# A change to a kernel

A Trainium2 kernel in raw Bass. Each change is traced through the code before it is run; then its result is given, and at the end why.

## The inputs

The reference program's inputs, by name, type and shape:

~~~text
x: float32 [16, 64, 512]
ctx_1024: float32 [16, 1601, 512]
L0_xattn_Wq: float32 [512, 512]
L0_xattn_bq: float32 [512]
L0_xattn_Wkv: float32 [512, 1024]
L0_xattn_bkv: float32 [1024]
L0_xattn_Wout: float32 [512, 512]
L0_xattn_bout: float32 [512]
L0_attn_Wq: float32 [512, 512]
L0_attn_Wk: float32 [512, 512]
L0_attn_Wv: float32 [512, 512]
L0_attn_Wo: float32 [512, 512]
L0_ffn_w1: float32 [8, 2048, 512]
L0_ffn_w2: float32 [8, 512, 1024]
L0_ffn_router_w: float32 [8, 512]
~~~

## The kernel

This version passes the check below. Parts that the changes do not touch are left out, as marked.

~~~python
from contextlib import ExitStack
import concourse.bass as bass
from concourse import mybir
F32 = mybir.dt.float32
F32R = mybir.dt.float32r
U32 = mybir.dt.uint32
I32 = mybir.dt.int32
ALU = mybir.AluOpType
ACT = mybir.ActivationFunctionType
AX = mybir.AxisListType
P = 128
B, LQ, D = 16, 64, 512
LC = 1601
H, HD = 16, 32
SCALE = HD ** -0.5
LN_EPS = 1e-5
LIN_EPS = 1e-6
NT = B * LQ
TT = NT // P
DT = D // P
# ... lines 21 to 23 left out
CW = 256
CHUNKS = 6
CHUNK_W = [CW] * (CHUNKS - 1) + [LC2 - CW * (CHUNKS - 1)]
# ... lines 27 to 30 left out
BANK = 512
BLOCK = 256
SLOTS = (2 * NT + E * (BLOCK - 1)) // BLOCK
# ... lines 34 to 51 left out
UNITS, AT = plan_units()
NU = len(UNITS)
LAST_OF_CHUNK = [max(n for n, u in enumerate(UNITS) if u[1] == c) for c in range(CHUNKS)]
# ... lines 55 to 59 left out
def build(nc, x, ctx, wq, bq, wk, wv, bk, bv, wout, bout, lwq, lwk, lwv, lwo, router, w1, w2, out):
    q_parts = nc.dram_tensor("q_parts", (2, D, NT), F32, kind="Internal").ap()
    attn_t = nc.dram_tensor("attn_t", (D, NT), F32, kind="Internal").ap()
    rows_in = nc.dram_tensor("rows_in", (SLOTS * BLOCK, D), F32, kind="Internal").ap()
    rows_out = nc.dram_tensor("rows_out", (SLOTS * BLOCK, D), F32, kind="Internal").ap()
    with ExitStack() as whole:
        ident = whole.enter_context(nc.sbuf_tensor("ident", [P, P], F32))
        cross_attention(nc, ident, x, ctx, wq, bq, wk, wv, bk, bv, q_parts, attn_t, rows_in, rows_out)
        x2 = whole.enter_context(nc.sbuf_tensor("x2", [P, TT, D], F32))
        weight = whole.enter_context(nc.sbuf_tensor("weight", [P, TT, 8], F32))
        place = whole.enter_context(nc.sbuf_tensor("place", [P, 2, TT], U32))
        slot_expert = whole.enter_context(nc.sbuf_tensor("slot_expert", [1, SLOTS + 1], I32))
        slot_pairs = whole.enter_context(nc.sbuf_tensor("slot_pairs", [1, 1], I32))
        linear_attention(nc, ident, x, attn_t, wout, bout, lwq, lwk, lwv, lwo, router,
                         x2, weight, place, slot_expert, slot_pairs, rows_in)
        experts(nc, ident, x2, weight, place, slot_expert, slot_pairs, rows_in, rows_out, w1, w2, out)
def cross_attention(nc, ident, x, ctx, wq, bq, wk, wv, bk, bv, q_parts, attn_t, rows_in, rows_out):
# ... lines 77 to 211 stand in the diff
        k_t = [sb(f"k_t{i}", [P, DT, LC2]) for i in range(2)]
        v = [sb(f"v{i}", [P, JT, D]) for i in range(2)]
# ... lines 214 to 220 stand in the diff
        row_sum = sb("row_sum", [P, 2])
        row_inv = sb("row_inv", [P, 2])
# ... lines 223 to 233 stand in the diff
        zeroed = sem("zeroed")
        q_loaded = [sem("q_loaded0"), sem("q_loaded1")]
        k_hi_done, k_lo_done, v_hi_done, v_lo_done = sem("k_hi_done"), sem("k_lo_done"), sem("v_hi_done"), sem("v_lo_done")
        scores_done, max_done, neg_done, exp_done = sem("scores_done"), sem("max_done"), sem("neg_done"), sem("exp_done")
# ... lines 238 to 242 left out
        pieces = SLOTS * BLOCK * D // piece // (B - 1)
        rows_flat = rows_in.rearrange("n d -> (n d)").rearrange("(k p c) -> k p c", p=P, c=RB * P // 2)
        SC = [(c * BANK, min(BANK, LC2 - c * BANK)) for c in range(4)]
        TG = [list(range(g * 4, min(g * 4 + 4, JT))) for g in range(4)]
# ... lines 247 to 252 stand in the diff
            with engine.Fori(0, (B - 2) // 2) as i:
                batch(i * 2 + 1, 1, True)
                batch(i * 2 + 2, 0, True)
            batch(B - 1, 1, False)
# ... lines 257 to 260 left out
        def splits_at(b, p, kv):
            found = []
            for c in range(CHUNKS):
# ... lines 264 to 270 left out
        def _(sp):
            def load_ctx(b, c):
                n = CHUNKS * b + c
                if positive(n - 1):
                    sp.wait_ge(ctx_lo_done, n - 1)
                w = DT * CHUNK_W[c]
                sp.dma_start(ctx_raw[c % 2][:, 0:w], ctx[b, :, bass.ds(DT * CW * c, w)] if isinstance(b, int)
                             else ctx[bass.ds(b, 1), :, DT * CW * c:DT * CW * c + w].rearrange("a p n -> p (a n)")
                             ).then_inc(ctx_loaded[c % 2], 16)
            def load_q(b, half):
                for part in range(2):
                    for e in range(2):
                        for copy in range(2):
# ... lines 284 to 286 left out
                            sp.dma_start(q_blocks[half][row:row + HD, :, part, LQ * e:LQ * e + LQ].bitcast(F32), src
                                         ).then_inc(q_loaded[half], 16)
            def batch(b, par, kv):
                if not kv:
                    tail = rows_out[(2 * PAIRS_MIN + 3) * BLOCK:, :].rearrange("(p r) d -> p (r d)", p=P)
                    w = zeros.shape[1]
                    sp.dma_start(tail.rearrange("p (r c) -> p r c", c=w),
                                 zeros[:].unsqueeze(1).to_broadcast([P, tail.shape[1] // w, w])).then_inc(tail_zeroed, 16)
                for p in range(PAIRS):
                    if p == 1 and positive(b):
                        sp.wait_ge(o_done, PAIRS * b)
                        sp.dma_start(attn_t.rearrange("(g p) n -> p g n", p=P)[:, :, bass.ds((b - 1) * LQ, LQ)],
                                     o_t[:]).then_inc(o_stored, 16)
                    if kv:
                        for k in range(pieces * p // PAIRS, pieces * (p + 1) // PAIRS):
                            sp.dma_start(rows_flat[bass.ds(b * pieces + k, 1)].rearrange("a p c -> (a p) c"), zeros[:]
                                         ).then_inc(rows_zeroed, 16)
                        for b_of, c in splits_at(b, p, kv):
                            load_ctx(b_of, c)
# ... lines 306 to 318 stand in the diff
            sp.wait_ge(o_stored, 16 * B)
            sp.wait_ge(rows_zeroed, 16 * pieces * (B - 1))
            sp.wait_ge(tail_zeroed, 16)
        @block.gpsimd
        def _(pool):
            def split_ctx(b, c, ks):
                n = CHUNKS * b + c
                w = DT * CHUNK_W[c]
                pool.wait_ge(ctx_hi_done, n + 1)
                if positive(ks):
                    pool.wait_ge(k_lo_done, ks)
                nc.gpsimd.tensor_tensor(ctx_lo[c % 2][:, 0:w], ctx_raw[c % 2][:, 0:w],
                                        ctx_hi[c % 2][:, 0:w].bitcast(F32), ALU.subtract).then_inc(ctx_lo_done, 1)
# ... lines 332 to 340 left out
            def batch(b, par, kv):
                chunks = CHUNKS * (b + 1) + (2 if isinstance(b, int) and b == 0 else 1)
                for p in range(PAIRS):
# ... lines 344 to 348 left out
                    nc.gpsimd.tensor_tensor(v_parts[:, :, 1, :], v[par][:, :, 64 * p:64 * p + 64],
                                            v_parts[:, :, 0, :].bitcast(F32), ALU.subtract).then_inc(v_lo_done, 1)
                    for b_of, c in splits_at(b, p, kv):
                        split_ctx(b_of, c, ks)
                        chunks = chunks + 1
# ... lines 354 to 359 stand in the diff
            for par in range(2):
                pool.wait_ge(zeroed, 3 + par)
                nc.gpsimd.memset(v[par][64:128, JT - 1, :], 0.0).then_inc(zeroed, 1)
            pool.wait_ge(zeroed, 5)
            for c in range(CHUNKS + 2):
                split_ctx(c // CHUNKS, c % CHUNKS, 0)
            for p in range(2):
                split_k(0, 0, p, CHUNKS + 2)
            over_batches(pool, batch)
        @block.vector
        def _(dve):
            def split_ctx(b, c):
                n = CHUNKS * b + c
                w = DT * CHUNK_W[c]
                dve.wait_ge(ctx_loaded[c % 2], (b * (CHUNKS // 2) + c // 2 + 1) * 16)
                if positive(n - 1):
                    before, at = (b, c - 2) if c >= 2 else (b - 1, c - 2 + CHUNKS)
                    dve.wait_ge(kv_done, NU * before + LAST_OF_CHUNK[at] + 1)
                nc.vector.tensor_copy(ctx_hi[c % 2][:, 0:w], ctx_raw[c % 2][:, 0:w]).then_inc(ctx_hi_done, 1)
            def split_k(b, par, p):
                s, g = p % 2, p // 2
                if p % 2 == 0:
                    dve.wait_ge(kv_copied, NU * b + K_WHOLE[p] + 1)
# ... lines 383 to 387 left out
            def outputs(n, p):
                s, g = p % 2, p // 2
                dve.wait_ge(pv_done, n + 1)
                for part in range(2):
                    nc.vector.tensor_reduce(o_sum[:, part, :], ps_o[64 * part:64 * part + 64, 0:2].rearrange("p h c -> p c h"),
                                            AX.X, ALU.add).then_inc(o_halves, 1)
                dve.wait_ge(o_halves, (n + 1) * 2)
                for e in range(2):
                    own = slice(HD * e, HD * e + HD)
                    ins = nc.vector.scalar_tensor_tensor(
                        out=o_t[64 * s + HD * e:64 * s + HD * e + HD, g, :], in0=o_sum[own, 0, LQ * e:LQ * e + LQ],
                        scalar=bv_sb[own, p:p + 1], in1=o_sum[own, 1, LQ * e:LQ * e + LQ], op0=ALU.add, op1=ALU.add)
                ins.then_inc(o_done, 1)
            def guard(n, p):
                q = p % 2
                dve.wait_ge(scores_done, n + 1)
                nc.vector.tensor_reduce(row_max[:, q:q + 1], ps_s[:, 0:LC], AX.X, ALU.max).then_inc(max_done, 1)
                dve.wait_ge(max_done, n + 1)
                nc.vector.tensor_scalar(neg_max[:, q:q + 1], row_max[:, q:q + 1], -SCALE, None, ALU.mult
                                        ).then_inc(neg_done, 1)
            def normalise(n, p):
                q = p % 2
# ... lines 410 to 416 stand in the diff
                dve.wait_ge(pt_hi_done, n * NG + g + 1)
                nc.vector.tensor_tensor(probs_t[0:m, j:j + k, 1, :], ps_turned[g][0:m, 0:k, :],
                                        probs_t[0:m, j:j + k, 0, :].bitcast(F32), ALU.subtract).then_inc(pt_lo_done, 1)
            def batch(b, par, kv):
                for p in range(PAIRS):
# ... lines 422 to 428 left out
                    for b_of, c in splits_at(b, p, kv):
                        split_ctx(b_of, c)
# ... lines 431 to 434 left out
                    rest(n, 3)
                    if two_on and p != PAIRS - 2:
                        split_k(*two_on)
                    if one_on:
# ... lines 439 to 446 stand in the diff
            split_k(0, 0, 1)
            normalise(0, 0)
            over_batches(dve, batch)
            outputs(PAIRS * B - 1, PAIRS - 1)
        @block.scalar
        def _(act):
            def copy_unit(b, par, n):
                kind, c, which = UNITS[n]
                bank = (NU * par + n) % 2
                act.wait_ge(kv_done, NU * b + n + 1)
                if n == 0 and not (isinstance(b, int) and b < 2):
                    act.wait_ge(k_lo_done, PAIRS * (b - 1))
                    act.wait_ge(v_lo_done, PAIRS * (b - 1))
                if kind == "K":
                    w = CHUNK_W[c]
                    nc.scalar.activation(k_t[par][:, which, CW * c:CW * c + w], ps_kv[bank][:, 0:w], ACT.Identity,
                                         bias=bk_sb[:, which:which + 1]).then_inc(kv_copied, 1)
                else:
                    m = rows(which)
                    nc.scalar.copy(v[par][0:m, which, :], ps_kv[bank][0:m, :]).then_inc(kv_copied, 1)
            def copy_group(n, p, g):
# ... lines 468 to 470 left out
                    act.wait_ge(pv_done, n)
                nc.scalar.copy(probs_t[0:m, j:j + k, 0, :], ps_turned[g][0:m, 0:k, :]).then_inc(pt_hi_done, 1)
            def exponent(n, p):
                q = p % 2
# ... lines 475 to 481 stand in the diff
                if p == 0:
                    act.wait_ge(kv_copied, NU * (b + 1))
                if positive(n):
                    act.wait_ge(pv_done, n)
                nc.scalar.copy(v_parts[:, :, 0, :], v[par][:, :, 64 * p:64 * p + 64]).then_inc(v_hi_done, 1)
            def batch(b, par, kv):
                for p in range(PAIRS):
                    n = PAIRS * b + p
                    for g in range(NG):
                        copy_group(n, p, g)
                        if g == 0:
                            round_v(b, par, p)
                        if g == NG - 1 and later(b, par, p, 1):
# ... lines 495 to 503 stand in the diff
        def _(pe):
            def unit(b, par, n):
                kind, c, which = UNITS[n]
                bank = ps_kv[(NU * par + n) % 2]
                if n == 0 or UNITS[n - 1][1] != c:
                    pe.wait_ge(ctx_lo_done, CHUNKS * b + c + 1)
                total = NU * b + n
# ... lines 511 to 513 left out
                for k in range(DT):
                    hi = ctx_hi[c % 2][:, k * w:(k + 1) * w]
                    lo = ctx_lo[c % 2][:, k * w:(k + 1) * w]
# ... lines 517 to 530 left out
            def scores(b, p):
                n = PAIRS * b + p
                half = p // 4
                pe.wait_ge(k_lo_done, n + 1)
                if p % 4 == 0:
                    pe.wait_ge(q_loaded[half], 128 * (b + 1))
# ... lines 537 to 553 left out
            def turn(n, q, g):
# ... lines 555 to 565 left out
            def batch(b, par, kv):
                for p in range(PAIRS):
                    n = PAIRS * b + p
                    one_on = later(b, par, p, 1)
                    def beside(gap):
                        for u in AT[p][gap] if kv else ():
                            unit(b + 1, 1 - par, u)
                    turn(n, p % 2, 0)
                    beside(0)
                    turn(n, p % 2, 1)
                    beside(1)
                    turn(n, p % 2, 2)
                    if one_on:
                        scores(one_on[0], one_on[2])
                    turn(n, p % 2, 3)
# ... lines 581 to 588 stand in the diff
                     x2, weight, place, slot_expert, slot_pairs, rows_in):
    with ExitStack() as mem:
        def sb(name, shape, dt=F32):
            return mem.enter_context(nc.sbuf_tensor(name, shape, dt))
        def sem(name):
            return mem.enter_context(nc.semaphore(name))
        xs = sb("xs2", [P, TT, D])
        o_t = sb("o_t2", [P, DT, NT])
        xn = sb("xn2", [P, TT, D])
        xn_t = sb("xn_t2", [P, DT, NT])
# ... lines 599 to 601 left out
        stats = sb("stats2", [P, TT, 6])
        mean_var = sb("mean_var2", [P, TT, 2])
        std = sb("std2", [P, TT])
        rstd = sb("rstd2", [P, TT])
        q_t = sb("lq_t", [P, DT, NT])
# ... lines 607 to 625 left out
        before = sb("before", [P, P])
# ... lines 627 to 642 left out
        def norm_rows(eng, t, source_ready, source, sems):
            stats_done, aggr_done, var_done, std_done, rstd_done, xn_done = sems
            if t < TT:
                source_ready(t)
                nc.vector.bn_stats(stats[:, t, :], source[:, t, :]).then_inc(stats_done, 1)
                eng.wait_ge(stats_done, t + 1)
                nc.vector.bn_aggr(mean_var[:, t, :], stats[:, t, :]).then_inc(aggr_done, 1)
                eng.wait_ge(aggr_done, t + 1)
                nc.vector.tensor_scalar(std[:, t:t + 1], mean_var[:, t, 1:2], LN_EPS, None, ALU.add).then_inc(var_done, 1)
            if t >= 1:
                r = t - 1
                eng.wait_ge(std_done, r + 1)
                nc.vector.reciprocal(rstd[:, r:r + 1], std[:, r:r + 1]).then_inc(rstd_done, 1)
                eng.wait_ge(rstd_done, r + 1)
                nc.vector.tensor_scalar(xn[:, r, :], source[:, r, :], mean_var[:, r, 0:1], rstd[:, r:r + 1],
                                        ALU.subtract, ALU.mult).then_inc(xn_done, 1)
        with ExitStack() as stage:
            def sem(name):
                return stage.enter_context(nc.semaphore("c1_" + name))
            o_loaded = [sem(f"o_loaded{i}") for i in range(4)]
            x_loaded = [sem(f"x_loaded{i}") for i in range(4)]
            bias_loaded = sem("bias_loaded")
# ... lines 665 to 667 left out
            norm_sems = [sem(n) for n in ("stats", "aggr", "var", "std", "rstd", "xn")]
            turned, xnt_done = sem("turned"), sem("xnt_done")
            block = stage.enter_context(nc.Block())
            @block.sync
            def _(sp):
                sp.dma_start(w_sb["wout"][:], wout.rearrange("(t p) n -> p t n", p=P)).then_inc(w_loaded["wout"], 16)
                for i in range(4):
                    part = slice(i * NT // 4, (i + 1) * NT // 4)
                    sp.dma_start(o_t[:, :, part], attn_t.rearrange("(g p) n -> p g n", p=P)[:, :, part]
                                 ).then_inc(o_loaded[i], 16)
                    if i == 0:
                        sp.dma_start(bout_sb[:], bout).then_inc(bias_loaded, 16)
                    sp.dma_start(xs[:, 2 * i:2 * i + 2, :], x.rearrange("(t p) d -> p t d", p=P)[:, 2 * i:2 * i + 2, :]
                                 ).then_inc(x_loaded[i], 16)
                for name, w in (("lwq", lwq), ("lwk", lwk), ("lwv", lwv), ("lwo", lwo)):
                    sp.dma_start(w_sb[name][:], w.rearrange("(t p) n -> p t n", p=P)).then_inc(w_loaded[name], 16)
                sp.dma_start(router_sb[:], router.rearrange("p (t e) -> p t e", t=DT)).then_inc(router_loaded, 16)
                for name in ("lwq", "lwk", "lwv", "lwo"):
                    sp.wait_ge(w_loaded[name], 16)
                sp.wait_ge(router_loaded, 16)
            @block.scalar
            def _(act):
                for t in range(TT + 1):
                    if t < TT:
                        act.wait_ge(norm_sems[2], t + 1)
                        nc.scalar.activation(std[:, t:t + 1], std[:, t:t + 1], ACT.Sqrt).then_inc(norm_sems[3], 1)
                    if t >= 1:
                        act.wait_ge(turned, t)
                        nc.scalar.copy(xn_t[:, :, (t - 1) * P:t * P],
                                       ps[2 + (t - 1) % 2][:].rearrange("p (k c) -> p k c", k=DT)).then_inc(xnt_done, 1)
            @block.vector
            def _(dve):
                def add_bias(t):
                    dve.wait_ge(x_loaded[t // 2], 16)
                    nc.vector.tensor_tensor(xs[:, t, :], xs[:, t, :], bout_sb[:], ALU.add).then_inc(x_biased, 1)
                def ready(t):
                    if t + 2 < TT:
                        add_bias(t + 2)
                    dve.wait_ge(proj_done, t + 1)
                    dve.wait_ge(x_biased, t + 1)
                    nc.vector.tensor_tensor(x2[:, t, :], ps[t % 2][:], xs[:, t, :], ALU.add).then_inc(x_added, 1)
                    dve.wait_ge(x_added, t + 1)
                dve.wait_ge(bias_loaded, 16)
                for t in range(2):
                    add_bias(t)
                for t in range(TT + 1):
                    norm_rows(dve, t, ready, x2, norm_sems)
            @block.tensor
            def _(pe):
                pe.wait_ge(w_loaded["wout"], 16)
                for t in range(TT + 2):
# ... lines 719 to 726 left out
                    if t >= 2:
                        r = t - 2
                        pe.wait_ge(norm_sems[5], r + 1)
                        if r >= 2:
                            pe.wait_ge(xnt_done, r - 1)
# ... lines 732 to 734 left out
                        last.then_inc(turned, 1)
        with ExitStack() as stage:
            def sem(name):
                return stage.enter_context(nc.semaphore("c2_" + name))
# ... lines 739 to 744 left out
            norm_sems = [sem(n) for n in ("stats", "aggr", "var", "std", "rstd", "xn")]
            turned, xnt_done = sem("turned"), sem("xnt_done")
            block = stage.enter_context(nc.Block())
# ... lines 748 to 758 left out
            def _(pe):
                for n in range(NF):
                    if n >= 4:
                        pe.wait_ge(mapped, n - 3)
                    for k in range(DT):
                        if n < TT:
                            g, half = n // 2, n % 2
# ... lines 766 to 771 left out
                for t in range(TT + TURN):
# ... lines 773 to 809 left out
                    if 0 <= r < TT:
                        pe.wait_ge(att_done, r + 1)
                        if r - (TURN - ATT_T) >= 1:
                            pe.wait_ge(xnt_done, r - (TURN - ATT_T))
# ... lines 814 to 829 left out
                    if 0 <= r < TT:
                        pe.wait_ge(norm_sems[5], r + 1)
                        pe.wait_ge(att_copied, min(TT, r + 1 + TURN - ATT_T))
                        if r >= 1:
                            pe.wait_ge(xnt_done, r)
# ... lines 835 to 837 left out
                        last.then_inc(turned, 1)
            @block.vector
            def _(dve):
                for i in range(2):
                    nc.vector.memset(v_two[i][:], 0.0).then_inc(zero_done, 1)
                for buf in (same_head, head_of, ones_two):
                    nc.vector.memset(buf[:], 0.0).then_inc(zero_done, 1)
# ... lines 845 to 851 left out
                for n in range(NF + 1):
# ... lines 853 to 857 left out
                    if n >= 1:
                        r = n - 1
                        dve.wait_ge(expo_done, r + 1)
                        nc.vector.scalar_tensor_tensor(out=mapped_to(r), in0=ps_map[r % 4], scalar=0.0,
                                                       in1=expo[r % 2][:], op0=ALU.max, op1=ALU.add).then_inc(mapped, 1)
# ... lines 863 to 901 left out
            def _(act):
# ... lines 903 to 934 left out
            def _(pool):
                nc.gpsimd.iota(lane[:], pattern=[[1, E]], base=0, channel_multiplier=0,
                               allow_small_or_imprecise_dtypes=True)
        with ExitStack() as stage:
            def sem(name):
                return stage.enter_context(nc.semaphore("c3_" + name))
# ... lines 941 to 945 left out
            block = stage.enter_context(nc.Block())
            @block.tensor
            def _(pe):
                for t in range(TT):
                    for k in range(DT):
                        last = nc.tensor.matmul(ps[2][:, t * E:(t + 1) * E], xn_t[:, k, t * P:(t + 1) * P],
                                                router_sb[:, k, :], start=(k == 0), stop=(k == DT - 1))
                last.then_inc(gated, 1)
                pe.wait_ge(consts, 3)
                pe.wait_ge(chosen_done, 1)
                picks = chosen[:].rearrange("p t e -> p (t e)")
                nc.tensor.matmul(ps[0][:, 0:TT * E], before[:], picks, start=True, stop=True)
                nc.tensor.matmul(ps[1][:, 0:TT * E], all_ones[:], picks, start=True, stop=True).then_inc(ranked, 1)
            @block.vector
            def _(dve):
# ... lines 961 to 1018 left out
            def _(pool):
                nc.gpsimd.memset(all_ones[:], 1.0).then_inc(consts, 1)
                nc.gpsimd.iota(slot[:], pattern=[[1, SLOTS + 1]], base=0, channel_multiplier=0,
                               allow_small_or_imprecise_dtypes=True).then_inc(consts, 1)
                pool.wait_ge(consts, 2)
                nc.gpsimd.affine_select(out=before[:], in_=all_ones[:], compare_op=ALU.is_gt, fill=0.0, base=0,
                                        pattern=[[1, P]], channel_multiplier=-1).then_inc(consts, 1)
                pool.wait_ge(placed, 1)
                for t in range(TT):
                    for k in range(2):
                        nc.gpsimd.indirect_dma_start(
                            out=rows_in, out_offset=bass.IndirectOffsetOnAxis(ap=place[:, k, t:t + 1], axis=0),
                            in_=xn[:, t, :], in_offset=None).then_inc(dispatched, 16)
                pool.wait_ge(dispatched, 16 * 2 * TT)
            @block.scalar
            def _(act):
                act.wait_ge(gneg_done, 1)
                for t in range(TT):
                    nc.scalar.activation(logits[:, t, :], ps[2][:, t * E:(t + 1) * E], ACT.Exp, bias=small[:, 1, t:t + 1],
                                         accum_out=small[:, 2, t:t + 1]).then_inc(gexp_done, 1)
def experts(nc, ident, x2, weight, place, slot_expert, slot_pairs, rows_in, rows_out, w1, w2, out):
    with ExitStack() as mem:
        def sb(name, shape, dt=F32):
            return mem.enter_context(nc.sbuf_tensor(name, shape, dt))
        def sem(name):
            return mem.enter_context(nc.semaphore("e_" + name))
        RAW = 4
# ... lines 1046 to 1077 left out
        block = mem.enter_context(nc.Block())
# ... lines 1079 to 1089 left out
        def _(sp):
# ... lines 1091 to 1116 left out
        def _(pool):
            def slot(s, par, turn, last):
                for c in range(NW2):
                    pool.wait_ge(w2_hi_done, NW2 * s + c + 1)
                    nc.gpsimd.tensor_tensor(w2_lo[par][:, WC * c:WC * c + WC, :], w2_raw[c % 2][:],
                                            w2_hi[par][:, WC * c:WC * c + WC, :].bitcast(F32), ALU.subtract
                                            ).then_inc(w2_lo_done, 1)
            end = over_slots(pool, slot)
            for r in range(RB):
                pool.wait_ge(down_stored[r], 16 * (end + 1))
            nc.gpsimd.tensor_tensor(stored_mark[:], ident[:, 0:1], ident[:, 1:2], ALU.subtract).then_inc(all_stored, 1)
            pool.wait_ge(all_stored, 1)
            for t in range(TT):
                for k in range(2):
                    n = 2 * t + k
                    if n >= TAKEN:
                        pool.wait_ge(weighed, n - TAKEN + 1)
                    nc.gpsimd.indirect_dma_start(
                        out=taken[n % TAKEN][:], out_offset=None, in_=rows_out,
                        in_offset=bass.IndirectOffsetOnAxis(ap=place[:, k, t:t + 1], axis=0)).then_inc(taken_done[n % TAKEN], 16)
        @block.scalar
        def _(act):
# ... lines 1139 to 1198 left out
        def _(dve):
# ... lines 1200 to 1242 left out
        def _(pe):
# ... lines 1244 to 1251 left out
            def up(s, par, u):
# ... lines 1253 to 1258 left out
                for side in range(2):
                    for k in range(DT):
                        hi, lo = w1_hi[u % RAW][:, k, side, :], w1_lo[u % RAW][:, k, side, :]
# ... lines 1262 to 1292 left out
def kernel(x, ctx_1024, L0_xattn_Wq, L0_xattn_bq, L0_xattn_Wkv, L0_xattn_bkv, L0_xattn_Wout, L0_xattn_bout,
# ... lines 1294 to 1299 left out
    ctx = np.zeros((B + 1, DT, P, LC2), np.float32)
    ctx[:B, :, :, :LC] = np.asarray(ctx_1024).transpose(0, 2, 1).reshape(B, DT, P, LC)
    ctx = np.concatenate([ctx[:, :, :, c * CW:c * CW + CHUNK_W[c]].transpose(0, 2, 1, 3).reshape(B + 1, P, -1)
# ... lines 1303 to 1321 left out
    args.append(nc.dram_tensor(_OUT, (NT, D), F32, kind="ExternalOutput").ap())
# ... lines 1323 to 1326 left out
~~~

## The check

Each version is built for the chip and then run in the instruction-level simulator with its race detector on. The run must end, and the outputs must be finite and agree with the reference within bounds. A version can fail by a data race, a semaphore race, a deadlock, NaN or inf, wrong values, a read of memory that it has not written, or a refusal by the build. The simulator fills memory that was never written with NaN and refuses most reads of bytes that still belong to an earlier tile.

## Change 1, to the kernel above

~~~diff
--- before.py
+++ after.py
@@ -77,135 +77,19 @@
     with ExitStack() as mem:
         def sb(name, shape, dt=F32):
             return mem.enter_context(nc.sbuf_tensor(name, shape, dt))
+        def sem(name):
+            return mem.enter_context(nc.semaphore(name))
         wk_hi = sb("wk_hi", [P, DT, D], F32R)
         wk_lo = sb("wk_lo", [P, DT, D], F32R)
         wv_hi = sb("wv_hi", [P, DT, D], F32R)
         wv_lo = sb("wv_lo", [P, DT, D], F32R)
+        bq_sb = sb("bq_sb", [P, DT])
         bk_sb = sb("bk_sb", [P, DT])
         bv_sb = sb("bv_sb", [2 * HD, PAIRS])
-        queries(nc, ident, x, wq, bq, wk, wv, bk, bv, wk_hi, wk_lo, wv_hi, wv_lo, bk_sb, bv_sb, q_parts)
-        attend(nc, ident, ctx, wk_hi, wk_lo, wv_hi, wv_lo, bk_sb, bv_sb, q_parts, attn_t, rows_in, rows_out)
-def queries(nc, ident, x, wq, bq, wk, wv, bk, bv, wk_hi, wk_lo, wv_hi, wv_lo, bk_sb, bv_sb, q_parts):
-    with ExitStack() as mem:
-        def sb(name, shape, dt=F32):
-            return mem.enter_context(nc.sbuf_tensor(name, shape, dt))
-        def sem(name):
-            return mem.enter_context(nc.semaphore(name))
-        xs = sb("xs", [P, TT, D])
-        xn = sb("xn", [P, TT, D])
-        xn_t = sb("xn_t", [P, DT, NT])
-        wq_sb = sb("wq_sb", [P, DT, D])
-        wk_raw = sb("wk_raw", [P, DT, D])
-        wv_raw = sb("wv_raw", [P, DT, D])
-        bq_sb = sb("bq_sb", [P, DT])
         stats = sb("stats", [P, TT, 6])
         mean_var = sb("mean_var", [P, TT, 2])
         std = sb("std", [P, TT])
         rstd = sb("rstd", [P, TT])
-        q_t = sb("q_t", [P, DT, NT])
-        q_hi = sb("q_hi", [P, DT, NT], F32R)
-        q_lo = sb("q_lo", [P, DT, NT], F32R)
-        ps_t = [mem.enter_context(nc.psum_tensor(f"ps_t{i}", [P, DT, P], F32)) for i in range(2)]
-        ps_q = [mem.enter_context(nc.psum_tensor(f"ps_q{i}", [P, BANK], F32)) for i in range(2)]
-        x_loaded = [sem(f"x_loaded{i}") for i in range(4)]
-        wq_loaded, bias_loaded = sem("wq_loaded"), sem("bias_loaded")
-        wk_loaded, wv_loaded = sem("wk_loaded"), sem("wv_loaded")
-        ident_zero, ident_made = sem("ident_zero"), sem("ident_made")
-        stats_done, var_done, std_done, rstd_done = sem("stats_done"), sem("var_done"), sem("std_done"), sem("rstd_done")
-        xn_done, transposed, xnt_done = sem("xn_done"), sem("transposed"), sem("xnt_done")
-        q_done, q_copied, q_hi_done, q_lo_done = sem("q_done"), sem("q_copied"), sem("q_hi_done"), sem("q_lo_done")
-        w_hi_done, w_lo_done, q_stored = sem("w_hi_done"), sem("w_lo_done"), sem("q_stored")
-        block = mem.enter_context(nc.Block())
-        @block.sync
-        def _(sp):
-            xv = x.rearrange("(t p) d -> p t d", p=P)
-            for i in range(4):
-                sp.dma_start(xs[:, 2 * i:2 * i + 2, :], xv[:, 2 * i:2 * i + 2, :]).then_inc(x_loaded[i], 16)
-            sp.dma_start(wq_sb[:], wq.rearrange("(t p) n -> p t n", p=P)).then_inc(wq_loaded, 16)
-            sp.dma_start(bq_sb[:], bq).then_inc(bias_loaded, 16)
-            sp.dma_start(bk_sb[:], bk).then_inc(bias_loaded, 16)
-            sp.dma_start(bv_sb[:], bv).then_inc(bias_loaded, 16)
-            sp.dma_start(wk_raw[:], wk.rearrange("(t p) n -> p t n", p=P)).then_inc(wk_loaded, 16)
-            sp.dma_start(wv_raw[:], wv.rearrange("(t p) n -> p t n", p=P)).then_inc(wv_loaded, 16)
-            sp.wait_ge(q_hi_done, 1)
-            sp.dma_start(q_parts[0].rearrange("(g p) n -> p g n", p=P), q_hi[:].bitcast(F32)).then_inc(q_stored, 16)
-            sp.wait_ge(q_lo_done, 1)
-            sp.dma_start(q_parts[1].rearrange("(g p) n -> p g n", p=P), q_lo[:].bitcast(F32)).then_inc(q_stored, 16)
-            sp.wait_ge(q_stored, 32)
-        @block.gpsimd
-        def _(pool):
-            nc.gpsimd.memset(ident[:], 0.0).then_inc(ident_zero, 1)
-            pool.wait_ge(ident_zero, 1)
-            nc.gpsimd.affine_select(out=ident[:], in_=ident[:], compare_op=ALU.not_equal, fill=1.0, base=0,
-                                    pattern=[[-1, P]], channel_multiplier=1).then_inc(ident_made, 1)
-            pool.wait_ge(wk_loaded, 16)
-            pool.wait_ge(w_hi_done, 1)
-            nc.gpsimd.tensor_tensor(wk_lo[:], wk_raw[:], wk_hi[:].bitcast(F32), ALU.subtract).then_inc(w_lo_done, 1)
-            pool.wait_ge(wv_loaded, 16)
-            pool.wait_ge(w_hi_done, 2)
-            nc.gpsimd.tensor_tensor(wv_lo[:], wv_raw[:], wv_hi[:].bitcast(F32), ALU.subtract).then_inc(w_lo_done, 1)
-        @block.vector
-        def _(dve):
-            for t in range(TT):
-                dve.wait_ge(x_loaded[t // 2], 16)
-                nc.vector.bn_stats(stats[:, t, :], xs[:, t, :]).then_inc(stats_done, 1)
-                dve.wait_ge(stats_done, t + 1)
-                nc.vector.bn_aggr(mean_var[:, t, :], stats[:, t, :]).then_inc(var_done, 1)
-            dve.wait_ge(var_done, TT)
-            nc.vector.tensor_scalar(std[:], mean_var[:, :, 1], LN_EPS, None, ALU.add).then_inc(var_done, 1)
-            dve.wait_ge(std_done, 1)
-            nc.vector.reciprocal(rstd[:], std[:]).then_inc(rstd_done, 1)
-            dve.wait_ge(rstd_done, 1)
-            for t in range(TT):
-                nc.vector.tensor_scalar(xn[:, t, :], xs[:, t, :], mean_var[:, t, 0:1], rstd[:, t:t + 1],
-                                        ALU.subtract, ALU.mult).then_inc(xn_done, 1)
-            dve.wait_ge(wk_loaded, 16)
-            nc.vector.tensor_copy(wk_hi[:], wk_raw[:]).then_inc(w_hi_done, 1)
-            dve.wait_ge(wv_loaded, 16)
-            nc.vector.tensor_copy(wv_hi[:], wv_raw[:]).then_inc(w_hi_done, 1)
-            dve.wait_ge(q_copied, 2 * DT)
-            nc.vector.tensor_copy(q_hi[:], q_t[:]).then_inc(q_hi_done, 1)
-            dve.wait_ge(q_hi_done, 1)
-            nc.vector.tensor_tensor(q_lo[:], q_t[:], q_hi[:].bitcast(F32), ALU.subtract).then_inc(q_lo_done, 1)
-        @block.scalar
-        def _(act):
-            act.wait_ge(var_done, TT + 1)
-            nc.scalar.activation(std[:], std[:], ACT.Sqrt).then_inc(std_done, 1)
-            for t in range(TT):
-                act.wait_ge(transposed, t + 1)
-                nc.scalar.copy(xn_t[:, :, t * P:(t + 1) * P], ps_t[t % 2][:]).then_inc(xnt_done, 1)
-            act.wait_ge(bias_loaded, 48)
-            for n in range(2 * DT):
-                g, half = n // 2, n % 2
-                act.wait_ge(q_done, n + 1)
-                nc.scalar.activation(q_t[:, g, half * BANK:(half + 1) * BANK], ps_q[n % 2][:], ACT.Identity,
-                                     bias=bq_sb[:, g:g + 1]).then_inc(q_copied, 1)
-        @block.tensor
-        def _(pe):
-            pe.wait_ge(ident_made, 1)
-            for t in range(TT):
-                pe.wait_ge(xn_done, t + 1)
-                if t >= 2:
-                    pe.wait_ge(xnt_done, t - 1)
-                for k in range(DT):
-                    last = nc.tensor.transpose(ps_t[t % 2][:, k, :], xn[:, t, k * P:(k + 1) * P], ident[:])
-                last.then_inc(transposed, 1)
-            pe.wait_ge(xnt_done, TT)
-            pe.wait_ge(wq_loaded, 16)
-            for n in range(2 * DT):
-                g, half = n // 2, n % 2
-                if n >= 2:
-                    pe.wait_ge(q_copied, n - 1)
-                for k in range(DT):
-                    last = nc.tensor.matmul(ps_q[n % 2][:], wq_sb[:, k, g * P:(g + 1) * P],
-                                            xn_t[:, k, half * BANK:(half + 1) * BANK], start=(k == 0), stop=(k == DT - 1))
-                last.then_inc(q_done, 1)
-def attend(nc, ident, ctx, wk_hi, wk_lo, wv_hi, wv_lo, bk_sb, bv_sb, q_parts, attn_t, rows_in, rows_out):
-    with ExitStack() as mem:
-        def sb(name, shape, dt=F32):
-            return mem.enter_context(nc.sbuf_tensor(name, shape, dt))
-        def sem(name):
-            return mem.enter_context(nc.semaphore(name))
         ctx_raw = [sb(f"ctx_raw{i}", [P, DT * CHUNK_MAX]) for i in range(2)]
         ctx_hi = [sb(f"ctx_hi{i}", [P, DT * CHUNK_MAX], F32R) for i in range(2)]
         ctx_lo = [sb(f"ctx_lo{i}", [P, DT * CHUNK_MAX], F32R) for i in range(2)]
@@ -214,7 +98,8 @@
         k_parts = sb("k_parts", [P, LC2], F32R)
         v_parts = sb("v_parts", [P, JT, 2, 2 * HD], F32R)
         q_blocks = [sb(f"q_blocks{i}", [P, PAIRS // 2, 2, P], F32R) for i in range(2)]
-        probs = [sb(f"probs{i}", [P, LC]) for i in range(2)]
+        probs_both = sb("probs_both", [P, 2 * LC])
+        probs = [probs_both[:, i * LC:(i + 1) * LC] for i in range(2)]
         probs_t = sb("probs_t", [P, JT, 2, P], F32R)
         row_max = sb("row_max", [P, 2])
         neg_max = sb("neg_max", [P, 2])
@@ -223,11 +108,28 @@
         o_sum = sb("o_sum", [2 * HD, 2, P])
         o_t = sb("o_t", [P, DT, LQ])
         zeros = sb("zeros", [P, RB * P // 2])
+        k_room, v_room = k_t[1][:].rearrange("p g n -> p (g n)"), v[1][:].rearrange("p t n -> p (t n)")
+        q_room = probs_t[:].rearrange("p t i n -> p (t i n)")
+        xs = k_room[:, 0:TT * D].rearrange("p (t d) -> p t d", t=TT)
+        wq_sb = k_room[:, TT * D:(TT + DT) * D].rearrange("p (t d) -> p t d", t=DT)
+        xn_t = v_room[:, 0:DT * NT].rearrange("p (t n) -> p t n", t=DT)
+        wk_raw = v_room[:, DT * NT:DT * (NT + D)].rearrange("p (t d) -> p t d", t=DT)
+        wv_raw = probs_both[:, 0:DT * D].rearrange("p (t d) -> p t d", t=DT)
+        q_hi = [q_room[:, i * BANK:(i + 1) * BANK] for i in range(2)]
+        q_lo = [q_room[:, (2 + i) * BANK:(3 + i) * BANK] for i in range(2)]
         ps_s = mem.enter_context(nc.psum_tensor("ps_s", [P, 4 * BANK], F32))
         ps_kv = [mem.enter_context(nc.psum_tensor(f"ps_kv{i}", [P, BANK], F32)) for i in range(2)]
         ps_pt = mem.enter_context(nc.psum_tensor("ps_pt", [P, 4, P], F32))
         ps_o = mem.enter_context(nc.psum_tensor("ps_o", [P, 4, P], F32))
         ps_turned = [ps_pt, ps_o, ps_pt, ps_pt]
+        x_loaded = [sem(f"x_loaded{i}") for i in range(4)]
+        wq_loaded, bias_loaded = sem("wq_loaded"), sem("bias_loaded")
+        wk_loaded, wv_loaded = sem("wk_loaded"), sem("wv_loaded")
+        ident_zero, ident_made = sem("ident_zero"), sem("ident_made")
+        stats_done, var_done, std_done, rstd_done = sem("stats_done"), sem("var_done"), sem("std_done"), sem("rstd_done")
+        xn_done, turned, xnt_done = sem("xn_done"), sem("turned"), sem("xnt_done")
+        q_done, q_hi_done, q_lo_done, q_stored = sem("q_done"), sem("q_hi_done"), sem("q_lo_done"), sem("q_stored")
+        w_hi_done, w_lo_done = sem("w_hi_done"), sem("w_lo_done")
         ctx_loaded = [sem("ctx_loaded0"), sem("ctx_loaded1")]
         ctx_hi_done, ctx_lo_done = sem("ctx_hi_done"), sem("ctx_lo_done")
         kv_done, kv_copied = sem("kv_done"), sem("kv_copied")
@@ -247,6 +149,15 @@
         NG = len(TG)
         def rows(j):
             return TAIL if j == JT - 1 else P
+        TURN_FROM, QUERY_FROM = 8, 16
+        NQ = 2 * DT
+        def start_steps():
+            for u in range(NU):
+                yield "unit", u
+                if TURN_FROM <= u < TURN_FROM + TT:
+                    yield "turn", u - TURN_FROM
+                if QUERY_FROM <= u < QUERY_FROM + NQ:
+                    yield "query", u - QUERY_FROM
         block = mem.enter_context(nc.Block())
         def over_batches(engine, batch):
             batch(0, 0, True)
@@ -306,13 +217,32 @@
                         if p in (4, PAIRS - 1):
                             sp.wait_ge(scores_done, PAIRS * b + (PAIRS // 2 if p == 4 else PAIRS))
                             load_q(b + 1, 0 if p == 4 else 1)
-            for c in range(2):
+            sp.dma_start(wk_raw, wk.rearrange("(t p) n -> p t n", p=P)).then_inc(wk_loaded, 16)
+            load_ctx(0, 0)
+            sp.dma_start(bk_sb[:], bk).then_inc(bias_loaded, 16)
+            sp.dma_start(bv_sb[:], bv).then_inc(bias_loaded, 16)
+            sp.dma_start(bq_sb[:], bq).then_inc(bias_loaded, 16)
+            sp.dma_start(wv_raw, wv.rearrange("(t p) n -> p t n", p=P)).then_inc(wv_loaded, 16)
+            xv = x.rearrange("(t p) d -> p t d", p=P)
+            for i in range(4):
+                sp.dma_start(xs[:, 2 * i:2 * i + 2, :], xv[:, 2 * i:2 * i + 2, :]).then_inc(x_loaded[i], 16)
+            load_ctx(0, 1)
+            sp.dma_start(wq_sb, wq.rearrange("(t p) n -> p t n", p=P)).then_inc(wq_loaded, 16)
+            for c in range(2, CHUNKS):
                 load_ctx(0, c)
+            for n in range(NQ):
+                g, half = n // 2, n % 2
+                if n == NQ // 2:
+                    load_ctx(1, 0)
+                for part, (done, buf) in enumerate(((q_hi_done, q_hi), (q_lo_done, q_lo))):
+                    sp.wait_ge(done, n + 1)
+                    sp.dma_start(q_parts[part, g * P:(g + 1) * P, half * BANK:(half + 1) * BANK],
+                                 buf[n % 2].bitcast(F32)).then_inc(q_stored, 16)
+            sp.wait_ge(q_stored, 2 * NQ * 16)
             sp.wait_ge(zeroed, 5)
             load_q(0, 0)
             load_q(0, 1)
-            for c in range(2, CHUNKS + 2):
-                load_ctx(c // CHUNKS, c % CHUNKS)
+            load_ctx(1, 1)
             over_batches(sp, batch)
             sp.wait_ge(o_done, PAIRS * B)
             sp.dma_start(attn_t.rearrange("(g p) n -> p g n", p=P)[:, :, (B - 1) * LQ:], o_t[:]).then_inc(o_stored, 16)
@@ -354,6 +284,10 @@
                     if two_on:
                         pool.wait_ge(v_lo_done, n + 1)
                         split_k(*two_on, chunks)
+            nc.gpsimd.memset(ident[:], 0.0).then_inc(ident_zero, 1)
+            pool.wait_ge(ident_zero, 1)
+            nc.gpsimd.affine_select(out=ident[:], in_=ident[:], compare_op=ALU.not_equal, fill=1.0, base=0,
+                                    pattern=[[-1, P]], channel_multiplier=1).then_inc(ident_made, 1)
             nc.gpsimd.memset(zeros[:], 0.0).then_inc(zeroed, 1)
             for half in range(2):
                 nc.gpsimd.memset(q_blocks[half][:].bitcast(F32), 0.0).then_inc(zeroed, 1)
@@ -410,7 +344,7 @@
                 dve.wait_ge(exp_done, n + 1)
                 nc.vector.reciprocal(row_inv[:, q:q + 1], row_sum[:, q:q + 1]).then_inc(inv_done, 1)
                 dve.wait_ge(inv_done, n + 1)
-                nc.vector.tensor_scalar(probs[q][:], probs[q][:], row_inv[:, q:q + 1], None, ALU.mult
+                nc.vector.tensor_scalar(probs[q], probs[q], row_inv[:, q:q + 1], None, ALU.mult
                                         ).then_inc(probs_done, 1)
             def rest(n, g):
                 m, k, j = rows(TG[g][0]), len(TG[g]), TG[g][0]
@@ -439,8 +373,45 @@
                         normalise(n + 1, one_on[2])
                     if two_on and p == PAIRS - 2:
                         split_k(*two_on)
-            for c in range(CHUNKS + 2):
-                split_ctx(c // CHUNKS, c % CHUNKS)
+            def rest_of_weights(i, raw, hi, lo):
+                dve.wait_ge(w_hi_done, i + 1)
+                nc.vector.tensor_tensor(lo[:], raw, hi[:].bitcast(F32), ALU.subtract).then_inc(w_lo_done, 1)
+            def norm_x():
+                for t in range(TT):
+                    dve.wait_ge(x_loaded[t // 2], 16)
+                    nc.vector.bn_stats(stats[:, t, :], xs[:, t, :]).then_inc(stats_done, 1)
+                    dve.wait_ge(stats_done, t + 1)
+                    nc.vector.bn_aggr(mean_var[:, t, :], stats[:, t, :]).then_inc(var_done, 1)
+                dve.wait_ge(var_done, TT)
+                nc.vector.tensor_scalar(std[:], mean_var[:, :, 1], LN_EPS, None, ALU.add).then_inc(var_done, 1)
+                dve.wait_ge(std_done, 1)
+                nc.vector.reciprocal(rstd[:], std[:]).then_inc(rstd_done, 1)
+                dve.wait_ge(rstd_done, 1)
+                for t in range(TT):
+                    nc.vector.tensor_scalar(xs[:, t, :], xs[:, t, :], mean_var[:, t, 0:1], rstd[:, t:t + 1],
+                                            ALU.subtract, ALU.mult).then_inc(xn_done, 1)
+            def rest_of_query(n):
+                dve.wait_ge(q_hi_done, n + 1)
+                if n >= 2:
+                    dve.wait_ge(q_stored, 2 * 16 * (n - 1))
+                nc.vector.scalar_tensor_tensor(
+                    out=q_lo[n % 2], in0=ps_s[:, n % 4 * BANK:(n % 4 + 1) * BANK], scalar=bq_sb[:, n // 2:n // 2 + 1],
+                    in1=q_hi[n % 2].bitcast(F32), op0=ALU.add, op1=ALU.subtract).then_inc(q_lo_done, 1)
+            split_ctx(0, 0)
+            rest_of_weights(0, wk_raw, wk_hi, wk_lo)
+            rest_of_weights(1, wv_raw, wv_hi, wv_lo)
+            split_ctx(0, 1)
+            norm_x()
+            split_ctx(0, 2)
+            split_ctx(0, 3)
+            dve.wait_ge(bias_loaded, 48)
+            for n in range(NQ):
+                if QUERY_FROM + n == LAST_OF_CHUNK[2] + 1:
+                    split_ctx(0, 4)
+                rest_of_query(n)
+            split_ctx(0, 5)
+            for c in range(2):
+                split_ctx(1, c)
             dve.wait_ge(zeroed, 5)
             split_k(0, 0, 0)
             guard(0, 0)
@@ -475,7 +446,7 @@
                 act.wait_ge(neg_done, n + 1)
                 if positive(n - 1):
                     act.wait_ge(pt_done, (n - 1) * NG)
-                nc.scalar.activation(probs[q][:], ps_s[:, 0:LC], ACT.Exp, bias=neg_max[:, q:q + 1], scale=SCALE,
+                nc.scalar.activation(probs[q], ps_s[:, 0:LC], ACT.Exp, bias=neg_max[:, q:q + 1], scale=SCALE,
                                      accum_out=row_sum[:, q:q + 1]).then_inc(exp_done, 1)
             def round_v(b, par, p):
                 n = PAIRS * b + p
@@ -495,9 +466,26 @@
                             exponent(n + 1, (p + 1) % PAIRS)
                         for u in (AT[p][g] if g < 2 else AT[p][2] + AT[p][3] if g == NG - 1 else []) if kv else []:
                             copy_unit(b + 1, 1 - par, u)
+            for i, (loaded, raw, hi) in enumerate(((wk_loaded, wk_raw, wk_hi), (wv_loaded, wv_raw, wv_hi))):
+                act.wait_ge(loaded, 16)
+                nc.scalar.copy(hi[:], raw).then_inc(w_hi_done, 1)
             act.wait_ge(zeroed, 5)
-            for u in range(NU):
-                copy_unit(0, 0, u)
+            act.wait_ge(bias_loaded, 48)
+            for kind, k in start_steps():
+                if kind == "unit":
+                    copy_unit(0, 0, k)
+                    if k == TURN_FROM - 3:
+                        act.wait_ge(var_done, TT + 1)
+                        nc.scalar.activation(std[:], std[:], ACT.Sqrt).then_inc(std_done, 1)
+                elif kind == "turn":
+                    act.wait_ge(turned, k + 1)
+                    nc.scalar.copy(xn_t[:, :, k * P:(k + 1) * P], (ps_pt, ps_o)[k % 2][:]).then_inc(xnt_done, 1)
+                else:
+                    act.wait_ge(q_done, k + 1)
+                    if k >= 2:
+                        act.wait_ge(q_stored, 2 * 16 * (k - 1))
+                    nc.scalar.activation(q_hi[k % 2], ps_s[:, k % 4 * BANK:(k % 4 + 1) * BANK], ACT.Identity,
+                                         bias=bq_sb[:, k // 2:k // 2 + 1]).then_inc(q_hi_done, 1)
             exponent(0, 0)
             over_batches(act, batch)
         @block.tensor
@@ -581,8 +569,34 @@
                     beside(2)
                     values(n)
                     beside(3)
-            for u in range(NU):
-                unit(0, 0, u)
+            pe.wait_ge(ident_made, 1)
+            for kind, k in start_steps():
+                if kind == "unit":
+                    if k == 0:
+                        pe.wait_ge(w_lo_done, 1)
+                    elif UNITS[k][0] == "V" and UNITS[k][2] == 0:
+                        pe.wait_ge(w_lo_done, 2)
+                    unit(0, 0, k)
+                elif kind == "turn":
+                    pe.wait_ge(xn_done, k + 1)
+                    if k >= 2:
+                        pe.wait_ge(xnt_done, k - 1)
+                    for i in range(DT):
+                        last = nc.tensor.transpose((ps_pt, ps_o)[k % 2][:, i, :], xs[:, k, i * P:(i + 1) * P], ident[:])
+                    last.then_inc(turned, 1)
+                else:
+                    g, half = k // 2, k % 2
+                    if k == 0:
+                        pe.wait_ge(wq_loaded, 16)
+                        pe.wait_ge(xnt_done, TT)
+                    if k >= 4:
+                        pe.wait_ge(q_lo_done, k - 3)
+                    for i in range(DT):
+                        last = nc.tensor.matmul(ps_s[:, k % 4 * BANK:(k % 4 + 1) * BANK], wq_sb[:, i, g * P:(g + 1) * P],
+                                                xn_t[:, i, half * BANK:(half + 1) * BANK],
+                                                start=(i == 0), stop=(i == DT - 1))
+                    last.then_inc(q_done, 1)
+            pe.wait_ge(q_lo_done, NQ)
             scores(0, 0)
             over_batches(pe, batch)
 def linear_attention(nc, ident, x, attn_t, wout, bout, lwq, lwk, lwv, lwo, router,
~~~

### Trace

1. Hunks in order.
 - `queries`/`attend` become one body: `bq_sb`, `stats`, `mean_var`, `std`, `rstd` join `attend`'s memory; the old Block goes.
 - `probs` becomes two views of `probs_both`.
 - Views appear: `xs`, `wq_sb` in `k_t[1]`; `xn_t`, `wk_raw` in `v[1]`; `wv_raw` in `probs_both`; `q_hi`, `q_lo` pairs in `probs_t`. Semaphores are added.
 - `start_steps` interleaves units, 8 turns and 8 queries.
 - SP: loads, two stores per query on `q_stored`, later `load_q`.
 - Pool: `ident` is made first.
 - DVE: `probs[q]` loses `[:]`; weight remainders, `norm_x`, `rest_of_query` are added among `split_ctx` calls.
 - ACT: `probs[q]` again, weight rounding, square root, turned copies, `q_hi`.
 - PE: `ident_made`, `w_lo_done`, transposes to `ps_pt`/`ps_o`, queries to `ps_s` banks.

2. Do the views fit? `k_t[1]` holds 4·LC2 ≥ 6404 columns; `xs` takes 0..4096 and `wq_sb` 4096..6144. `xn_t` takes 0..4096 of `v[1]` and `wk_raw` 4096..6144. The pool memset `v[par][64:128, JT - 1, :]` begins at (JT-1)·512; 1601 rows in blocks of 128 give JT=13, so 6144, which is exactly past `wk_raw`. `wv_raw` takes 2048 of 3202. `probs_t` has 13·256=3328 columns and the query buffers take 2048. No overlap; all offsets are multiples of four bytes.

3. Are aliased rooms reused too early? ACT writes `k_t[1]` and `v[1]` in `copy_unit(1, 1, ...)`, which waits `kv_done` of a batch-1 unit. PE issues that after every transpose and query, and the Trainium skill states that matmuls complete in program order. `wk_raw` is last read by DVE before `w_lo_done` 1, and `wv_raw` before `w_lo_done` 2; PE waits for both. `exponent(0, 0)` writes `probs[0]` after `neg_done`, which DVE produces after both remainders. `probs_t` is first rewritten by a copy after `turn(0, ...)`; before that SP waits `q_stored, 2 * NQ * 16`, then issues `load_q`, and PE waits `q_loaded`. That final wait counts all 16 stores, so it is sound. The chain closes.

4. Does `norm_x` deadlock? DVE waits `std_done`. ACT produces it after `copy_unit(0, 0, 5)`, once `var_done` is 9, which DVE has already given. `plan_units` is left out; with 4 K units per chunk and 2 V units per full chunk, chunk 0 has six units. Unit 5 needs contexts 0 and 1 and `w_lo_done` 2, all ahead of `norm_x` on DVE. Turns begin after unit 8, in chunk 1, whose split also precedes `norm_x`. `split_ctx(0, 2)` waits for units 0..7 and `split_ctx(0, 3)` for units through 11. Turns 0..7 wait `xn_done`, issued before those splits. Nothing waits in a ring.

5. Middle trip of queries under the same count: `LAST_OF_CHUNK[2]` = 17, so at n=2 (16+2=18) DVE calls `split_ctx(0, 4)`, waiting units through 17. PE's order is unit 16, query 0, unit 17, query 1, so that arrives without query 2. SP at n=4 runs `load_ctx(1, 0)`, waiting `ctx_lo_done` 5, chunk 4, which was split at n=2. Query 7 follows unit 23, and `split_ctx(0, 5)` follows n=7. The order closes without a cycle, subject to the unseen plan.

6. PSUM. Query k uses bank k%4. For k=4, PE waits `q_lo_done` 1, DVE's reading of bank 0; DVE itself waited `q_hi_done` 1, so ACT's reading is finished too. DVE and ACT never read the same bank together. `pe.wait_ge(q_lo_done, NQ)` precedes `scores(0, 0)`. Turn k reuses `ps_pt`/`ps_o` after `xnt_done` k-1, the copy of turn k-2. Closed.

7. Operands of the new DVE instruction: `in0` is PSUM, `in1` is SBUF, `scalar` is `[P, 1]`; one PSUM tensor input, which the Trainium skill allows. `bq_sb` is covered by `bias_loaded` 48, the total of three loads, on both ACT and DVE. `ident` is written by pool before `ident_made`. Each `x_loaded[i]` has one load.

8. `q_hi[k % 2]` is rewritten every second query. ACT holds `act.wait_ge(q_stored, 2 * 16 * (k - 1))`; DVE holds `dve.wait_ge(q_stored, 2 * 16 * (n - 1))`. SP issues, per n, wait `q_hi_done` n+1, store hi, wait `q_lo_done` n+1, store lo, all incrementing the one `q_stored`. Which stores can be in flight when ACT waits for 32 at k=2?
 - hi(0) follows `q_hi_done` 1; lo(0) follows `q_lo_done` 1.
 - hi(1) follows `q_hi_done` 2. ACT gave that at k=1, where `if k >= 2` skips the `q_stored` wait.
 - lo(1) follows `q_lo_done` 2; DVE at n=1 likewise has no `q_stored` wait.
 So all four stores can be issued before anything waits on the semaphore, and up to 64 increments are available for a wait of 32.

9. Does the SP queue order them? SP waits on `q_hi_done` and `q_lo_done` between stores, which orders production of the data, not completion of earlier stores. The Trainium skill's DMA page says completion is not FIFO per issuing engine, and that two DMAs in flight sharing a semaphore let a wait pass on the later one's increments. Thus 16 from hi(0) and 16 from hi(1), or any mixture of per-engine increments, can make 32 while lo(0), or part of hi(0), has not finished. ACT at k=2 may then overwrite `q_hi[0]`, and DVE at n=2 `q_lo[0]`, while a store still reads it.

10. Last trip and the middle: at k=7 the wait is 192, meant for stores of n=0..5. Stores hi(6), and lo(6) once DVE finishes n=6, may already be issued, as ACT's k=6 wait was only 160. The same substitution is possible at every k from 2 to 7. By contrast, `ctx_loaded[c % 2]` alternates two semaphores, and each load waits `ctx_lo_done` n-1, so its counts have one possible author. `q_stored` has no such split by slot or by part.

11. Could a line elsewhere limit the stores to one pair in flight? SP's only `q_stored` wait is `sp.wait_ge(q_stored, 2 * NQ * 16)`, after the loop. The `load_ctx(1, 0)` at n=4 waits `ctx_lo_done` only. Nothing closes it.

12. Weighing: layout, engine order, PSUM reuse and operands hold. The fault is the partial wait on a shared DMA semaphore. It is a wait that different increments can meet, present in the program's ordering from k=2 on any schedule; the overwritten buffer is its possible data-race consequence. The forecast is that the detector rejects the `q_stored` wait as a semaphore race before any value is compared; a data-race report on `q_hi`/`q_lo` is the second possibility.

Verdict before the run: it fails with a semaphore race (chance of passing: 12 in 100).

### Result

The version failed with a semaphore race.

~~~text
SemaphoreRace: Activation (I-2284) waits for semaphore $120 q_stored >= 32, which can be met by SP (I-73) (incremented it to 16), SP (I-75) (incremented it to 32) and also by SP (I-77) (incremented it to 48), SP (I-79) (incremented it to 64): on hardware the wait may pass after either.
~~~

## Trying a fix

Steps 8 and 9 found it: Activation I-2284 is the k=2 wait for `q_stored` >= 32; SP I-73 and I-75 are the n=0 stores, I-77 and I-79 the n=1 stores. Each buffer slot needs its own count, shared by both parts because ACT also relies on `q_lo` being finished.

~~~diff
--- before.py
+++ after.py
@@ -129,5 +129,6 @@
         stats_done, var_done, std_done, rstd_done = sem("stats_done"), sem("var_done"), sem("std_done"), sem("rstd_done")
         xn_done, turned, xnt_done = sem("xn_done"), sem("turned"), sem("xnt_done")
-        q_done, q_hi_done, q_lo_done, q_stored = sem("q_done"), sem("q_hi_done"), sem("q_lo_done"), sem("q_stored")
+        q_done, q_hi_done, q_lo_done = sem("q_done"), sem("q_hi_done"), sem("q_lo_done")
+        q_stored = [sem("q_stored0"), sem("q_stored1")]
         w_hi_done, w_lo_done = sem("w_hi_done"), sem("w_lo_done")
         ctx_loaded = [sem("ctx_loaded0"), sem("ctx_loaded1")]
@@ -238,6 +239,7 @@
                     sp.wait_ge(done, n + 1)
                     sp.dma_start(q_parts[part, g * P:(g + 1) * P, half * BANK:(half + 1) * BANK],
-                                 buf[n % 2].bitcast(F32)).then_inc(q_stored, 16)
-            sp.wait_ge(q_stored, 2 * NQ * 16)
+                                 buf[n % 2].bitcast(F32)).then_inc(q_stored[n % 2], 16)
+            for i in range(2):
+                sp.wait_ge(q_stored[i], NQ * 16)
             sp.wait_ge(zeroed, 5)
             load_q(0, 0)
@@ -394,5 +396,5 @@
                 dve.wait_ge(q_hi_done, n + 1)
                 if n >= 2:
-                    dve.wait_ge(q_stored, 2 * 16 * (n - 1))
+                    dve.wait_ge(q_stored[n % 2], 2 * 16 * (n // 2))
                 nc.vector.scalar_tensor_tensor(
                     out=q_lo[n % 2], in0=ps_s[:, n % 4 * BANK:(n % 4 + 1) * BANK], scalar=bq_sb[:, n // 2:n // 2 + 1],
@@ -484,5 +486,5 @@
                     act.wait_ge(q_done, k + 1)
                     if k >= 2:
-                        act.wait_ge(q_stored, 2 * 16 * (k - 1))
+                        act.wait_ge(q_stored[k % 2], 2 * 16 * (k // 2))
                     nc.scalar.activation(q_hi[k % 2], ps_s[:, k % 4 * BANK:(k % 4 + 1) * BANK], ACT.Identity,
                                          bias=bq_sb[:, k // 2:k // 2 + 1]).then_inc(q_hi_done, 1)
~~~

At trip k a slot has received k//2 pairs of stores, 32 each. Its next hi store needs `q_hi_done` k+1, which follows ACT's wait for those pairs; that also makes DVE's later wait safe, since the new increment follows all the increments it counts. Each slot ends at 128, or `NQ * 16`. The change costs one more semaphore. The main remaining risk is a fault elsewhere in the start-up that this message hid. Chance of passing: 82 in 100.

The patched version passed the check.

The run confirms that a count per slot removes the semaphore race; the patched version was not run on a chip. The patch cures the fault: every increment that a partial wait does not count is ordered after the wait or after the increments it counted. All of change 1 is kept. DVE's own wait is already implied by `q_hi_done` n+1 for n ≥ 2, and no run tested it alone.

## Why change 1 failed

The deciding rule is on the Trainium skill's DMA page: completion is not FIFO per issuing engine, so with two DMAs in flight on one semaphore a wait for part of the count can pass on the later one's increments. Before the change each part was stored once, from a buffer that was not rewritten before the only wait, which was for the full total of 32. By the same page, a chip running the failing version could overwrite `q_hi` or `q_lo` while its store still reads them.

The trace in hindsight. The forecast was right, by the true cause. Steps 8, 9 and 11 decided it. Steps 8 and 11 hold, and step 9 holds but for its first example: 16 increments from hi(0) and 16 from hi(1) cannot make the 32 while lo(0) is unfinished. Each of these 128-partition stores uses all 16 DMA engines, and an engine's increment lands only after its earlier writes, so all 16 increments of hi(1) imply all 16 of lo(0). The mixture that step 9 also names is the real case: some engines run ahead through the later stores while others have not finished the first. Recounted, the 160 at k=6 and the 192 at k=7 in step 10 hold too. Steps 2, 4 and 5 rest on left-out lines: step 2 infers JT=13, and steps 4 and 5 assume four K and two V units per chunk, as step 4 says. The patched version passed with layout, interleaving and `ps_s` reuse unchanged, which settles those doubts for the check; it settles nothing for the chip.

To carry over. When a wait for part of a DMA semaphore's total guards the reuse of a buffer, list every DMA that increments that semaphore and can be issued before the wait. If there are more than the wait counts, and the extra ones are not ordered after those it counts, give each slot its own semaphore or add a wait that orders the extra ones. When splitting it, recheck which other readers of the buffer the old wait covered.
